# A change to a kernel

A Trainium2 kernel in raw Bass. Each change is traced through the code before it is run; then its result is given, and at the end why.

## The inputs

From the reference program:

~~~python
kernel_name = 'mk_vit_tower_d1_tok_img1024_r4_246456'
~~~

The reference program's inputs, by name, type and shape:

~~~text
x: float32 [64, 96, 96, 3]
L0_tok_W_proj: float32 [256, 768]
L0_tok_b_proj: float32 [256]
L0_tok_pos_emb: float32 [36, 256]
L0_attn_Wq: float32 [256, 1024]
L0_attn_Wk: float32 [256, 1024]
L0_attn_Wv: float32 [256, 1024]
L0_attn_Wb: float32 [256, 8]
L0_attn_Wa: float32 [256, 8]
L0_attn_Wo: float32 [1024, 256]
L0_attn_ln1_w: float32 [256]
L0_attn_ln1_b: float32 [256]
L0_attn_ln2_w: float32 [256]
L0_attn_ln2_b: float32 [256]
L0_attn_W1: float32 [256, 1024]
L0_attn_b1: float32 [1024]
L0_attn_W2: float32 [1024, 256]
L0_attn_b2: float32 [256]
L0_ffn_norm_w: float32 [256]
L0_ffn_router_w: float32 [256, 8]
L0_ffn_w1: float32 [8, 256, 512]
L0_ffn_w3: float32 [8, 256, 512]
L0_ffn_w2: float32 [8, 512, 256]
~~~

## The kernel

This version passes the check below. Parts that the changes do not touch are left out, as marked.

~~~python
from contextlib import ExitStack
import concourse.bass as bass
from concourse import mybir
ALU = mybir.AluOpType
ACT = mybir.ActivationFunctionType
F32 = mybir.dt.float32
F16 = mybir.dt.float16
U32 = mybir.dt.uint32
AX_X = mybir.AxisListType.X
IMAGES = 64
SEQ = 36
D = 256
PATCH = 768
H, DK = 8, 128
F = 1024
E, FE = 8, 512
UNIT_IMAGES = 8
UNITS = IMAGES // UNIT_IMAGES
UT = UNIT_IMAGES * SEQ
TPU = 3
TT = UT // TPU
TILES = UNITS * TPU
KD = D // 128
KP = PATCH // 128
BATCH_IMAGES = 128 // H
BATCHES = IMAGES // BATCH_IMAGES
GROUPS = [(0, 3), (3, 3), (6, 2)]
EPS = 1e-5
LOOPS = 2
L2_EPS = 1e-6
WS = 64.0
OS = 16.0
QS = 256.0
ONE = 1
# ... lines 35 to 41 stand in the diff
    "weights0": "loaded0 loaded1 hi_done lo_done consts made".split(),
    "weights1": "loaded0 loaded1 hi_done lo_done consts made".split(),
}
for _r in range(1, LOOPS + 1):
    SEMAPHORES[f"moe{_r}"] = """sq_act sum_ready root_ready zn_ready zt_ready zt_hi zt_lo logit_ready shifted exp_ready
        order picked counted spread_ready spread_used places_ready gathered0 gathered1 gathered2 gathered3 xt_ready xt_hi
        xt_lo up1_ready up3_ready silu_ready g_ready gt_ready gt_hi gt_lo y_ready y_taken scattered0 scattered1 back0 back1
        used base_ready out_stored stored0 stored1""".split()
class Chain:
    def __init__(self, engine, sem, per_turn=0):
        self.engine, self.sem, self.per_turn, self.n = engine, sem, per_turn, 0
        self.base = 0
    def turn(self, base):
        self.base, self.n = base, 0
    def link(self, ins):
# ... lines 57 to 62 stand in the diff
    return [(hi_a, hi_b), (lo_a, hi_b), (hi_a, lo_b)]
def load_weights(nc, ctx, m, jobs):
    with ExitStack() as own:
        stage = [own.enter_context(nc.sbuf_tensor(f"w{m.round}_stage{i}", [128, 2048], F32)) for i in range(2)]
        loaded0, loaded1, hi_done, lo_done, consts, made = m.sems[f"weights{m.round}"]
        loaded = [loaded0, loaded1]
        pieces = []
        for src, hi, lo, n in jobs:
            for a in range(0, n, 2048):
                b = min(n, a + 2048)
                pieces.append((src[:, a:b], hi[:, a:b], lo[:, a:b], b - a))
        block = own.enter_context(nc.Block())
        @block.sync
        def _(sp):
            for t, (src, _, _, n) in enumerate(pieces):
                if t >= 2:
                    sp.wait_ge(lo_done, t - 1)
                sp.dma_start(stage[t % 2][:, 0:n], src).then_inc(loaded[t % 2], 16)
            if m.first:
                for phase, names in SEMAPHORES.items():
                    for name, s in zip(names, m.sems[phase]):
                        if not phase.startswith("weights") and not name.startswith(DMA_SEMAPHORES):
                            sp.sem_inc(s, ONE)
# ... lines 86 to 89 left out
        def _(act):
            for t, (_, hi, _, n) in enumerate(pieces):
                act.wait_ge(loaded[t % 2], 16 * (t // 2 + 1))
                nc.scalar.activation(hi, stage[t % 2][:, 0:n], ACT.Copy, scale=WS).then_inc(hi_done, 1)
        @block.vector
        def _(dve):
            for t, (_, hi, lo, n) in enumerate(pieces):
                dve.wait_ge(hi_done, t + 1)
                nc.vector.scalar_tensor_tensor(lo, stage[t % 2][:, 0:n], WS, hi, ALU.mult, ALU.subtract).then_inc(lo_done, 1)
# ... lines 99 to 103 left out
        else:
            @block.gpsimd
            def _(pool):
                nc.gpsimd.memset(m.ident[:], 0.0).then_inc(made, 1)
                nc.gpsimd.memset(m.head_ones[:], 0.0).then_inc(made, 1)
                nc.gpsimd.memset(m.minus_half[:], -0.5).then_inc(made, 1)
                pool.wait_ge(made, 3)
                nc.gpsimd.affine_select(out=m.ident[:], in_=m.ident[:], compare_op=ALU.not_equal, fill=1.0,
                                        base=0, pattern=[[-1, 128]], channel_multiplier=1).then_inc(made, 1)
                nc.gpsimd.affine_select(out=m.head_ones[:], in_=m.head_ones[:], compare_op=ALU.not_equal, fill=1.0,
                                        base=0, pattern=[[-1, H], [1, H]], channel_multiplier=0).then_inc(made, 1)
# ... lines 115 to 121 left out
def route_constants(nc, pool, m, made):
# ... lines 123 to 127 left out
    nc.gpsimd.iota(m.expert_no[:], [[1, E]], base=0, channel_multiplier=0, **exact).then_inc(made, 1)
    nc.gpsimd.iota(m.by128[:], [[128, IMAGES * SEQ // 128]], base=0, channel_multiplier=0, **exact).then_inc(made, 1)
    nc.gpsimd.iota(m.tile_no[:], [[1, SLOT_TILES]], base=0, channel_multiplier=0, **exact).then_inc(made, 1)
    nc.gpsimd.iota(m.row_no[:], [[1, 128]], base=0, channel_multiplier=0, **exact).then_inc(made, 1)
    nc.gpsimd.iota(m.name_of[:], [[1, 2], [2 * TT, TILES]], base=1, channel_multiplier=2, **exact).then_inc(made, 1)
    nc.gpsimd.iota(m.spare_row[:], [[128, SLOT_TILES]], base=2 * IMAGES * SEQ, channel_multiplier=1, **exact).then_inc(made, 1)
    pool.wait_ge(made, 10)
    nc.gpsimd.affine_select(out=m.earlier[:], in_=m.earlier[:], compare_op=ALU.is_gt, fill=0.0, base=0,
                            pattern=[[1, TT]], channel_multiplier=-1).then_inc(made, 1)
    nc.gpsimd.affine_select(out=m.not_first[:], in_=m.not_first[:], compare_op=ALU.is_gt, fill=0.0, base=0,
                            pattern=[[0, E], [1, TILES]], channel_multiplier=0).then_inc(made, 1)
    pool.wait_ge(made, 12)
def normalise(nc, dve, chain, m, src, dst, turn, k):
    nc.vector.memset(m.carry[:], 0.0)
    for j in range(TPU):
        ins = nc.vector.bn_stats(m.stats[:, j, :], src(j))
    chain.link(ins)
    nc.vector.memset(m.carry[:], 0.0)
    for j in range(TPU):
        ins = nc.vector.bn_aggr(m.mv[:, j, :], m.stats[:, j, :])
    chain.link(ins)
    nc.vector.tensor_scalar(m.vareps[:], m.mv[:, :, 1], EPS, None, ALU.add).then_inc(m.var_ready, 1)
    dve.wait_ge(m.root_ready, ONE + turn * m.roots_per_turn + k)
    for j in range(TPU):
        ins = nc.vector.tensor_scalar(dst(j), src(j), m.mv[:, j, 0:1], m.rstd[:, j:j + 1], ALU.subtract, ALU.mult)
    chain.link(ins)
def roots(nc, pool, m, turns, per_turn):
    with nc.gpsimd.Fori(0, turns) as u:
        for k in range(per_turn):
            pool.wait_ge(m.var_ready, ONE + u * per_turn + (k + 1))
            nc.gpsimd.tensor_tensor(m.rstd[0:TT, :], m.vareps[0:TT, :], m.minus_half[0:TT, 0:TPU],
                                    ALU.pow).then_inc(m.root_ready, 1)
def phase_tokens(nc, m):
    with ExitStack() as own:
        def sb(name, shape, dt):
            return own.enter_context(nc.sbuf_tensor(f"t{m.round}_" + name, shape, dt))
        (x_loaded, x_hi, x_lo, tok_ready, tok_taken, m.var_ready, m.root_ready, n_ready, nt_ready, nt_hi, nt_lo,
         order) = m.sems["tokens"]
# ... lines 166 to 170 left out
        LINKS = 8
# ... lines 172 to 174 left out
        def _(sp):
            sp.dma_start(xin[:], m.x[0]).then_inc(x_loaded, 16)
            with nc.sync.Fori(1, UNITS) as u:
# ... lines 178 to 182 left out
        def _(act):
# ... lines 184 to 191 left out
            with nc.scalar.Fori(0, UNITS - 1) as u:
# ... lines 193 to 199 left out
        def _(pe):
# ... lines 201 to 221 left out
            with nc.tensor.Fori(0, UNITS - 1) as u:
# ... lines 223 to 226 left out
        def _(dve):
            chain = Chain(dve, order)
            def split_x(u):
                dve.wait_ge(x_hi, ONE + u + 1)
                dve.wait_ge(tok_ready, ONE + u)
                nc.vector.tensor_tensor(xl[:], xin[:], xh[:], ALU.subtract).then_inc(x_lo, 1)
            def norms(u):
                chain.turn(ONE + u * LINKS)
                dve.wait_ge(tok_ready, ONE + u + 1)
                nc.vector.scalar_tensor_tensor(m.h[:, u, :], tok_ps, 1.0 / WS, m.pos[:], ALU.mult, ALU.add).then_inc(tok_taken, 1)
                dve.wait_ge(tok_taken, ONE + u + 1)
                hv = lambda j: m.h[:, u, j * D:(j + 1) * D]
                nv = lambda j: m.n1[:, u, j * D:(j + 1) * D]
                chain.link(nc.vector.tensor_tensor(m.h[:, u, :], m.h[:, u, :], m.bproj[:], ALU.add))
                normalise(nc, dve, chain, m, hv, nv, u, 1)
                dve.wait_ge(nt_ready, ONE + u)
                normalise(nc, dve, chain, m, nv, lambda j: n_tok[:, j, :], u, 2)
                for j in range(TPU):
                    ins = nc.vector.tensor_tensor(n_tok[:, j, :], n_tok[:, j, :], m.ln1_w[:], ALU.mult)
                chain.link(ins)
                for j in range(TPU):
                    ins = nc.vector.tensor_tensor(n_tok[:, j, :], n_tok[:, j, :], m.ln1_b[:], ALU.add)
                ins.then_inc(n_ready, 1)
                assert chain.n == LINKS, chain.n
            def split_nt(u):
                dve.wait_ge(nt_hi, ONE + u + 1)
                nc.vector.tensor_tensor(m.nt_lo[:, u, :, :], nt_ps, m.nt_hi[:, u, :, :], ALU.subtract).then_inc(nt_lo, 1)
            split_x(0)
            with nc.vector.Fori(0, UNITS - 1) as u:
                split_x(u + 1)
                norms(u)
                split_nt(u)
            norms(UNITS - 1)
# ... lines 260 to 266 stand in the diff
            return own.enter_context(nc.sbuf_tensor("g_" + name, shape, dt))
        qks = [sb(f"qks{p}", [128, 2, UT], F32) for p in range(2)]
        sq = [sb(f"sq{p}", [128, UT], F32) for p in range(2)]
        gsb = [sb(f"gsb{p}", [128, 4, UNIT_IMAGES // 2, 2 * SEQ], F32) for p in range(2)]
        qn_sb = sb("qn_sb", [H, UT], F32)
        ba_sb = sb("ba_sb", [2 * H, UT], F32)
        gram = sb("gram", [128, SEQ, 2 * SEQ], F32)
        gate = sb("gate", [128, 2, SEQ], F32)
        qn, norm2, rk = sb("qn", [128, SEQ], F32), sb("norm2", [128, 2, SEQ], F32), sb("rk", [128, 2, SEQ], F32)
        beta_k = sb("beta_k", [128, SEQ], F32)
        pool_carry = sb("pool_carry", [128, 1], F32)
# ... lines 278 to 289 stand in the diff
            def project(u, h):
                p = h % 2
                pe.wait_ge(qk_act, ONE + u * H + max(h - 1, 0))
                for c, (whi, wlo) in enumerate([(m.wq_hi, m.wq_lo), (m.wk_hi, m.wk_lo)]):
                    terms = [t for k in range(KD) for t in passes(
                        whi[:, k * H * DK + h * DK:k * H * DK + (h + 1) * DK],
                        wlo[:, k * H * DK + h * DK:k * H * DK + (h + 1) * DK],
                        m.nt_hi[:, u, k, :], m.nt_lo[:, u, k, :])]
                    for i, (a, b) in enumerate(terms):
                        last = nc.tensor.matmul(m.ps[:, 2 * p + c, 0:UT], a, b, start=(i == 0), stop=(i == len(terms) - 1))
                last.then_inc(qk_ready, 1)
            def products(u, h):
                p = h % 2
                qh, ql = m.qk_hi[p], m.qk_lo[p]
                pe.wait_ge(qk_hi, ONE + u * H + h + 1)
                pe.wait_ge(qk_lo, ONE + u * H + h + 1)
                pe.wait_ge(gram_taken, ONE + u * H + max(h - 1, 0))
                for i in range(UNIT_IMAGES):
                    out = m.ps[64 * (i % 2):64 * (i % 2) + 64, 4 + p, (i // 2) * 72:(i // 2) * 72 + 72]
                    k0 = UT + i * SEQ
                    kh, kl = qh[:, k0:k0 + 64], ql[:, k0:k0 + 64]
                    rh = qh[:, 0:2 * UT].rearrange("p (c t) -> p c t", c=2)[:, :, i * SEQ:(i + 1) * SEQ]
                    rl = ql[:, 0:2 * UT].rearrange("p (c t) -> p c t", c=2)[:, :, i * SEQ:(i + 1) * SEQ]
                    for n, (a, b) in enumerate(passes(kh, kl, rh, rl)):
                        last = nc.tensor.matmul(out, a, b, start=(n == 0), stop=(n == 2))
                last.then_inc(gram_ready, 1)
                pe.wait_ge(sq_ready, ONE + u * H + h + 1)
                nc.tensor.matmul(m.ps[0:H, 6, 0:UT], m.head_ones[:, h, :], sq[p][:], start=(h == 0),
                                 stop=(h == H - 1)).then_inc(sq_used, 1)
            with nc.tensor.Fori(0, UNITS) as u:
# ... lines 320 to 322 left out
                    m.nt_hi[:, u, k, :], m.nt_lo[:, u, k, :])]
                for i, (a, b) in enumerate(terms):
                    last = nc.tensor.matmul(m.ps[0:2 * H, 7, 0:UT], a, b, start=(i == 0), stop=(i == len(terms) - 1))
                last.then_inc(small_ready, 1)
                project(u, 0)
                for h in range(1, H):
                    project(u, h)
                    products(u, h - 1)
                products(u, H - 1)
        @block.scalar
        def _(act):
            def take(u, h, first):
                if h % 4 == 0 and not first:
                    act.wait_ge(stored[h // 4], u * 128)
                act.wait_ge(gram_ready, ONE + u * H + h + 1)
                nc.scalar.activation(gsb[h // 4][:, h % 4, :, :].rearrange("p c n -> p (c n)"),
                                     m.ps[:, 4 + h % 2, 0:PAIRS * 72], ACT.Copy).then_inc(gram_taken, 1)
            def unit(u, first):
                act.wait_ge(small_ready, ONE + u + 1)
                if not first:
                    act.wait_ge(small_stored, u * 48)
                nc.scalar.activation(ba_sb[:], m.ps[0:2 * H, 7, 0:UT], ACT.Sigmoid, scale=1.0 / WS).then_inc(small_taken, 1)
                for h in range(H):
                    p = h % 2
                    act.wait_ge(qk_ready, ONE + u * H + h + 1)
                    act.wait_ge(qk_lo, ONE + u * H + max(h - 1, 0))
                    act.wait_ge(sq_ready, ONE + u * H + max(h - 1, 0))
                    nc.scalar.activation(qks[p][:], m.ps[:, 2 * p:2 * p + 2, 0:UT], ACT.Silu, scale=1.0 / WS).then_inc(qk_act, 1)
                    act.wait_ge(qk_act, ONE + u * H + h + 1)
                    act.wait_ge(gram_ready, ONE + u * H + max(h - 1, 0))
                    nc.scalar.activation(m.qk_hi[p][:, 0:2 * UT].rearrange("p (c t) -> p c t", c=2), qks[p][:], ACT.Copy).then_inc(qk_hi, 1)
                    if h > 0:
                        take(u, h - 1, first)
                take(u, H - 1, first)
                act.wait_ge(sq_used, ONE + u * H + H)
                nc.scalar.activation(qn_sb[:], m.ps[0:H, 6, 0:UT], ACT.Copy).then_inc(small_taken, 1)
            unit(0, True)
            with nc.scalar.Fori(1, UNITS) as u:
                unit(u, False)
        @block.gpsimd
        def _(pool):
            def square(b, slot):
                n, h = b * SLOTS + slot, slot % H
                pool.wait_ge(qk_act, ONE + n + 1)
                pool.wait_ge(sq_used, ONE + b * SLOTS + (H if slot >= H else 0) + max(h - 1, 0))
                nc.gpsimd.tensor_tensor(sq[h % 2][:], qks[h % 2][:, 0, :], qks[h % 2][:, 0, :], ALU.mult).then_inc(sq_ready, 1)
            def decays(b):
                pool.wait_ge(loaded, 64 * b + 64)
                nc.gpsimd.tensor_tensor(pool_carry[:], m.minus_half[:, 0:1], m.minus_half[:, 0:1], ALU.mult)
                nc.gpsimd.affine_select(out=mask_alpha[:], in_=gate[:, 1, :].unsqueeze(1).to_broadcast([128, SEQ, SEQ]),
                                        compare_op=ALU.is_gt, fill=0.0, base=0, pattern=[[-1, SEQ], [1, SEQ]],
                                        channel_multiplier=0).then_inc(masks, 1)
            def inverse_roots(b):
                pool.wait_ge(sums, ONE + b + 1)
                nc.gpsimd.tensor_tensor(rk[:].rearrange("p c t -> p (c t)"), norm2[:].rearrange("p c t -> p (c t)"),
                                        m.minus_half[:], ALU.pow).then_inc(inv, 1)
                pool.wait_ge(inv, ONE + 2 * b + 1)
                nc.gpsimd.tensor_tensor(beta_k[:], gate[:, 0, :], rk[:, 0, :], ALU.mult).then_inc(inv, 1)
            def starts(b):
                pool.wait_ge(inv, ONE + 2 * b + 2)
                nc.gpsimd.tensor_tensor(pool_carry[:], m.minus_half[:, 0:1], m.minus_half[:, 0:1], ALU.mult)
                nc.gpsimd.affine_select(out=mask_beta[:], in_=beta_k[:].unsqueeze(2).to_broadcast([128, SEQ, SEQ]),
                                        compare_op=ALU.is_equal, fill=0.0, base=0, pattern=[[-1, SEQ], [1, SEQ]],
                                        channel_multiplier=0).then_inc(masks, 1)
            def scale(b, c):
                part = gram[:, :, SEQ:2 * SEQ] if c == 0 else gram[:, :, 0:SEQ]
                nc.gpsimd.tensor_tensor(part, part, rk[:, c, :].unsqueeze(1).to_broadcast([128, SEQ, SEQ]), ALU.mult).then_inc(scaled, 1)
            def batch(b, solve):
                for slot in range(SLOTS):
                    square(b, slot)
                    if solve:
                        if slot == FIRST - 3:
                            decays(b - 1)
                            inverse_roots(b - 1)
                        if slot == FIRST - 2:
                            starts(b - 1)
                            scale(b - 1, 0)
                        if slot == FIRST - 1:
                            scale(b - 1, 1)
            batch(0, False)
            with nc.gpsimd.Fori(1, BATCHES) as b:
                batch(b, True)
            decays(BATCHES - 1)
            inverse_roots(BATCHES - 1)
            starts(BATCHES - 1)
            scale(BATCHES - 1, 0)
            scale(BATCHES - 1, 1)
        @block.vector
        def _(dve):
            chain = Chain(dve, order)
            flat = lambda a: a.rearrange("p s t -> p (s t)")
            def low(b, slot):
                n, h, p = b * SLOTS + slot, slot % H, slot % 2
                dve.wait_ge(qk_hi, ONE + n + 1)
                dve.wait_ge(gram_ready, ONE + b * SLOTS + (H if slot >= H else 0) + max(h - 1, 0))
                nc.vector.tensor_tensor(m.qk_lo[p][:, 0:2 * UT].rearrange("p (c t) -> p c t", c=2), qks[p][:],
                                        m.qk_hi[p][:, 0:2 * UT].rearrange("p (c t) -> p c t", c=2), ALU.subtract).then_inc(qk_lo, 1)
            def squares(b):
                chain.turn(ONE + b * LINKS)
                dve.wait_ge(loaded, 64 * b + 64)
                diag = flat(gram[:])[:, SEQ:SEQ + (SEQ - 1) * (2 * SEQ + 1) + 1:2 * SEQ + 1]
                chain.link(nc.vector.tensor_scalar(norm2[:, 0, :], diag, L2_EPS, None, ALU.add))
                nc.vector.tensor_scalar(norm2[:, 1, :], qn[:], L2_EPS, None, ALU.add).then_inc(sums, 1)
            def matrices(b):
                dve.wait_ge(masks, ONE + 2 * b + 2)
# ... lines 428 to 441 stand in the diff
            def batch(b, solve):
                for slot in range(SLOTS):
                    low(b, slot)
                    if solve:
                        if slot == FIRST - 3:
                            squares(b - 1)
                        if slot == FIRST - 1:
                            matrices(b - 1)
                        if slot >= FIRST:
                            todo, k = SLOTS - FIRST, slot - FIRST
                            for i in range((SEQ - 1) * k // todo, (SEQ - 1) * (k + 1) // todo):
                                column(SEQ - 1 - i)
                if solve:
                    finish(b - 1)
            batch(0, False)
            with nc.vector.Fori(1, BATCHES) as b:
                batch(b, True)
            squares(BATCHES - 1)
            matrices(BATCHES - 1)
            for s in range(SEQ - 1, 0, -1):
                column(s)
            finish(BATCHES - 1)
        @block.sync
        def _(sp):
            def store_small(u):
                sp.wait_ge(small_taken, ONE + 2 * u + 1)
                settle(sp, small_taken)
                for c, dst in enumerate([m.beta_d, m.alpha_d]):
                    sp.dma_start(dst[u].rearrange("i h t -> h i t"),
                                 ba_sb[c * H:(c + 1) * H, :].rearrange("h (i t) -> h i t", t=SEQ)).then_inc(small_stored, 16)
            def store_grams(u):
                for b in range(2):
                    sp.wait_ge(gram_taken, ONE + u * H + 4 * b + 4)
                    settle(sp, gram_taken)
                    for par in range(2):
                        dst = m.gram_d[u].rearrange("(c par) h s n -> par h s c n", par=2)
                        for hh in range(4):
                            sp.dma_start(dst[par, 4 * b + hh], gsb[b][64 * par:64 * par + SEQ, hh, :, :]).then_inc(stored[b], 16)
                sp.wait_ge(small_taken, ONE + 2 * u + 2)
                settle(sp, small_taken)
                sp.dma_start(m.qn_d[u].rearrange("i h t -> h i t"),
                             qn_sb[:].rearrange("h (i t) -> h i t", t=SEQ)).then_inc(small_stored, 16)
            def load_batch(b):
                sp.wait_ge(small_stored, 96 * b + 96)
                sp.wait_ge(stored[0], 256 * b + 256)
                sp.wait_ge(stored[1], 256 * b + 256)
                settle(sp, stored[1])
                sp.dma_start(gate[:, 0, :], m.beta_b[b]).then_inc(loaded, 16)
                sp.dma_start(gate[:, 1, :], m.alpha_b[b]).then_inc(loaded, 16)
                sp.dma_start(qn[:], m.qn_b[b]).then_inc(loaded, 16)
                sp.dma_start(gram[:], m.gram_b[b]).then_inc(loaded, 16)
            def store_batch(b):
                dst = m.w_b[b]
# ... lines 495 to 500 stand in the diff
                    store_grams(2 * b + v)
            store_units(0)
# ... lines 503 to 510 stand in the diff
        def sb(name, shape, dt):
            return own.enter_context(nc.sbuf_tensor(f"m{m.round}_" + name, shape, dt))
        (w_loaded, v_ready, v_act, v_hi, v_lo, o_ready, o_hi, o_lo, wo_ready, x2_taken, n_ready, nt_ready, nt_hi, nt_lo,
         a_ready, a_act, a_hi, a_lo, y_ready, y_taken, order, m.var_ready, m.root_ready) = m.sems["mix"]
        m.roots_per_turn = 2
        vs = sb("vs", [128, 2, 512], F32)
        v_h = [sb(f"v_h{g}", [128, 1024], F16) for g in range(3)]
        v_l = [sb(f"v_l{g}", [128, 1024], F16) for g in range(3)]
        ot_h, ot_l = sb("ot_h", [128, H, UT], F16), sb("ot_l", [128, H, UT], F16)
        x2 = sb("x2", [TT, TPU * D], F32)
        n_tok = sb("n_tok", [TT, TPU, D], F32)
        ht_h, ht_l = sb("ht_h", [128, KD, UT], F16), sb("ht_l", [128, KD, UT], F16)
        a_s = [sb(f"a_s{p}", [128, UT], F32) for p in range(2)]
        at_h, at_l = sb("at_h", [128, F // 128, UT], F16), sb("at_l", [128, F // 128, UT], F16)
        tok_ps = m.ps[0:TT, 4:6, :].rearrange("p b n -> p (b n)")[:, 0:TPU * D]
        nt_ps = m.ps[:, 6:8, 0:UT]
        FC = F // 128
        VH = len(GROUPS) * 2
        LINKS = 9
        block = own.enter_context(nc.Block())
        @block.sync
        def _(sp):
            with nc.sync.Fori(0, UNITS) as u:
# ... lines 534 to 543 left out
        def _(pe):
# ... lines 545 to 584 left out
            def feed(u, mixed):
# ... lines 586 to 595 left out
                for f in range(FC):
                    if f == 0:
                        pe.wait_ge(o_hi, ONE + mixed * H)
                        pe.wait_ge(o_lo, ONE + mixed * H)
# ... lines 600 to 618 left out
            with nc.tensor.Fori(0, UNITS - 1) as u:
# ... lines 620 to 626 left out
        def _(act):
            def values(u):
                for t in range(VH):
# ... lines 630 to 633 left out
                    nc.scalar.activation(vs[0:rows, half, :], m.ps[0:rows, half, :], ACT.Silu, scale=1.0 / WS).then_inc(v_act, 1)
# ... lines 635 to 638 left out
            def heads(u):
                act.wait_ge(wo_ready, ONE + u)
                for h in range(H):
                    act.wait_ge(o_ready, ONE + u * H + h + 1)
                    nc.scalar.activation(ot_h[:, h, :], m.ps[:, 2 + h % 2, 0:UT], ACT.Copy, scale=OS / QS).then_inc(o_hi, 1)
            def feed(u):
# ... lines 645 to 648 left out
                for f in range(FC):
                    act.wait_ge(a_ready, ONE + u * FC + f + 1)
                    act.wait_ge(a_lo, ONE + u * FC + max(f - 1, 0))
                    nc.scalar.activation(a_s[f % 2][:], m.ps[:, 2 + f % 2, 0:UT], ACT.Gelu, scale=1.0 / WS,
# ... lines 653 to 657 left out
            with nc.scalar.Fori(0, UNITS - 1) as u:
# ... lines 659 to 663 left out
        def _(dve):
            chain = Chain(dve, order)
            def values(u):
                for t in range(VH):
# ... lines 668 to 670 left out
                    nc.vector.tensor_tensor(v_l[g][0:rows, half * 512:half * 512 + 512], vs[0:rows, half, :],
                                            v_h[g][0:rows, half * 512:half * 512 + 512], ALU.subtract).then_inc(v_lo, 1)
            def heads(u):
                for h in range(H):
                    dve.wait_ge(o_hi, ONE + u * H + h + 1)
                    nc.vector.scalar_tensor_tensor(ot_l[:, h, :], m.ps[:, 2 + h % 2, 0:UT], OS / QS, ot_h[:, h, :],
                                                   ALU.mult, ALU.subtract).then_inc(o_lo, 1)
            def second_norm(u):
                chain.turn(ONE + u * LINKS)
                dve.wait_ge(wo_ready, ONE + u + 1)
                nc.vector.scalar_tensor_tensor(x2[:], tok_ps, 1.0 / (WS * OS), m.n1[:, u, :], ALU.mult, ALU.add).then_inc(x2_taken, 1)
                dve.wait_ge(x2_taken, ONE + u + 1)
                normalise(nc, dve, chain, m, lambda j: x2[:, j * D:(j + 1) * D], lambda j: n_tok[:, j, :], u, 1)
                for j in range(TPU):
                    ins = nc.vector.tensor_tensor(n_tok[:, j, :], n_tok[:, j, :], m.ln2_w[:], ALU.mult)
                chain.link(ins)
                for j in range(TPU):
                    ins = nc.vector.tensor_tensor(n_tok[:, j, :], n_tok[:, j, :], m.ln2_b[:], ALU.add)
                ins.then_inc(n_ready, 1)
                chain.link(nc.vector.tensor_tensor(m.h[:, u, :], m.h[:, u, :], x2[:], ALU.add))
                for j in range(TPU):
                    ins = nc.vector.tensor_tensor(m.h[:, u, j * D:(j + 1) * D], m.h[:, u, j * D:(j + 1) * D], m.b2[:], ALU.add)
                chain.link(ins)
            def feed(u):
                dve.wait_ge(nt_hi, ONE + u + 1)
                nc.vector.tensor_tensor(ht_l[:], nt_ps, ht_h[:], ALU.subtract).then_inc(nt_lo, 1)
                for f in range(FC):
                    dve.wait_ge(a_hi, ONE + u * FC + f + 1)
                    nc.vector.tensor_tensor(at_l[:, f, :], a_s[f % 2][:], at_h[:, f, :], ALU.subtract).then_inc(a_lo, 1)
                dve.wait_ge(y_ready, ONE + u + 1)
                nc.vector.scalar_tensor_tensor(m.h[:, u, :], tok_ps, 1.0 / WS, m.h[:, u, :], ALU.mult, ALU.add).then_inc(y_taken, 1)
# ... lines 702 to 704 left out
                assert chain.n == LINKS, chain.n
            values(0)
            heads(0)
            with nc.vector.Fori(0, UNITS - 1) as u:
# ... lines 709 to 718 left out
def phase_moe(nc, m, last_round):
    sems = m.sems[f"moe{m.round}"]
    with ExitStack() as own:
        def sb(name, shape, dt):
            return own.enter_context(nc.sbuf_tensor(f"e{m.round}_" + name, shape, dt))
        (sq_act, sum_ready, root_ready, zn_ready, zt_ready, zt_hi, zt_lo, logit_ready, shifted, exp_ready, order, picked, counted,
         spread_ready, spread_used, places_ready, gathered0, gathered1, gathered2, gathered3, xt_ready, xt_hi, xt_lo,
         up1_ready, up3_ready, silu_ready, g_ready, gt_ready, gt_hi, gt_lo, y_ready, y_taken, scattered0, scattered1,
         back0, back1, used, base_ready, out_stored, stored0, stored1) = sems
        gathered, scattered, back, zn_stored = [gathered0, gathered1, gathered2, gathered3], [scattered0, scattered1], [back0, back1], [stored0, stored1]
# ... lines 729 to 736 left out
        total, inv, den = sb("total", [TT, TILES], F32), sb("inv", [TT, TILES], F32), sb("den", [TT, TILES], F32)
# ... lines 738 to 747 left out
        tiles, upto, before = sb("tiles", [TT, E], F32), sb("upto", [TT, E], F32), sb("before", [TT, E], F32)
# ... lines 749 to 774 left out
        def _(sp):
            with nc.sync.Fori(0, UNITS // 2) as i:
# ... lines 777 to 792 left out
        def _(pool):
            pool.wait_ge(sum_ready, 1 + ONE)
            nc.gpsimd.tensor_tensor(rms[:], ssv[:], m.minus_half[0:TT, 0:TILES], ALU.pow).then_inc(root_ready, 1)
# ... lines 796 to 817 left out
        def expert_loop(engine, body):
            body(0, 0, None, True, True)
            body(1, 1, None, True, True)
            with engine.Fori(1, (Q - 3) // 2) as i:
# ... lines 822 to 827 left out
        def _(pe):
# ... lines 829 to 865 left out
            def rows_over(q, buf, nth):
                pe.wait_ge(gathered[buf], nth * 16 + 16)
                pe.wait_ge(xt_hi, q + ONE)
                pe.wait_ge(xt_lo, q + ONE)
                for k in range(KD):
                    last = nc.tensor.transpose(m.ps[:, XT, k * 128:(k + 1) * 128], xs[buf][:, k * 128:(k + 1) * 128], m.ident[:])
# ... lines 872 to 918 left out
            with nc.tensor.Fori(0, (Q - 3) // 4) as i:
# ... lines 920 to 925 left out
        def _(act):
            for u in range(UNITS):
                last = nc.scalar.activation(scratch[2][:], m.n1[:, u, 2 * D:3 * D], ACT.Square, accum_out=ss[:, u * TPU + 2:u * TPU + 3])
# ... lines 929 to 940 left out
            def gated(q, p):
                act.wait_ge(up1_ready, q + (1 + ONE))
                nc.scalar.activation(si[p][:], m.ps[:, 2 * p, :], ACT.Silu, scale=1.0 / WS).then_inc(silu_ready, 1)
# ... lines 944 to 957 left out
        def _(dve):
            chain = Chain(dve, order)
            chain.turn(ONE)
            for u in range(UNITS):
                for j in range(2):
                    z = m.n1[:, u, j * D:(j + 1) * D]
                    ins = nc.vector.scalar_tensor_tensor(scratch[j][:], z, 1.0, z, ALU.mult, ALU.mult,
                                                         accum_out=ss[:, u * TPU + j:u * TPU + j + 1])
                chain.link(ins)
            dve.wait_ge(sq_act, UNITS + ONE)
            nc.vector.tensor_scalar(ssv[:], ss[:], 1.0 / D, RMS_EPS, ALU.mult, ALU.add).then_inc(sum_ready, 1)
            dve.wait_ge(root_ready, 1 + ONE)
            def normed(u):
# ... lines 971 to 974 left out
                for j in range(TPU):
                    ins = nc.vector.scalar_tensor_tensor(stage[b][:, j, :], m.n1[:, u, j * D:(j + 1) * D],
                                                         rms[:, u * TPU + j:u * TPU + j + 1], m.norm_w[:], ALU.mult, ALU.mult)
                ins.then_inc(zn_ready, 1)
            normed(0)
            for u in range(UNITS):
# ... lines 981 to 983 left out
                nc.vector.tensor_tensor(zt_l[u % 2][:], m.ps[:, 2 * (u % 2):2 * (u % 2) + 2, 0:UT], zt_h[u % 2][:], ALU.subtract).then_inc(zt_lo, 1)
            dve.wait_ge(logit_ready, UNITS + ONE)
            chain.link(nc.vector.tensor_scalar(flat(logit[:]), log_ps, 1.0 / WS, None, ALU.mult))
            for t in range(TILES):
                ins = nc.vector.max(top[:, t, :], logit[:, t, :])
            chain.link(ins)
            for t in range(TILES):
                ins = nc.vector.max_index(index[:, t, :], top[:, t, :], logit[:, t, :])
            chain.link(ins)
            chain.link(nc.vector.tensor_copy(pick[:], index[:, :, 0:2]))
            for c in range(2):
                ins = nc.vector.tensor_tensor(mask[c][:], pick[:, :, c].unsqueeze(1).to_broadcast([TT, E, TILES]),
                                              m.expert_no[:].unsqueeze(2).to_broadcast([TT, E, TILES]), ALU.is_equal)
            chain.link(ins)
            nc.vector.tensor_tensor(both[:], mask[0][:], mask[1][:], ALU.add).then_inc(picked, 1)
            nc.vector.tensor_tensor(ex[:], logit[:], top[:, :, 0:1].to_broadcast([TT, TILES, E]), ALU.subtract).then_inc(shifted, 1)
            dve.wait_ge(counted, 1 + ONE)
            chain.link(nc.vector.tensor_copy(flat(counts[:]), cnt_ps))
            chain.link(nc.vector.tensor_tensor_scan(flat(running[:]), flat(m.not_first[:]), flat(counts[:]), 0.0, ALU.mult, ALU.add))
            n_e = running[:, :, TILES - 1]
            chain.link(nc.vector.tensor_tensor(more[:], n_e.unsqueeze(2).to_broadcast([TT, E, TPE]),
                                               m.by128[:].unsqueeze(1).to_broadcast([TT, E, TPE]), ALU.is_gt))
            chain.link(nc.vector.tensor_reduce(tiles[:], more[:], AX_X, ALU.add))
            chain.link(nc.vector.tensor_tensor_scan(upto[:], m.ones_row[:], tiles[:], 0.0, ALU.mult, ALU.add))
            chain.link(nc.vector.tensor_tensor(before[:], upto[:], tiles[:], ALU.subtract))
            chain.link(nc.vector.tensor_scalar(before[:], before[:], 128.0, None, ALU.mult))
            chain.link(nc.vector.tensor_tensor(flat(place[:]), pre_ps, flat(running[:]), ALU.add))
            chain.link(nc.vector.tensor_tensor(place[:], place[:], counts[:], ALU.subtract))
            chain.link(nc.vector.tensor_tensor(place[:], place[:], before[:].unsqueeze(2).to_broadcast([TT, E, TILES]), ALU.add))
            for c in range(2):
                chain.link(nc.vector.tensor_tensor(chosen[:], mask[c][:], place[:], ALU.mult))
# ... lines 1015 to 1020 left out
            for n, (c, t0) in enumerate(STEPS):
                if n >= 2:
                    dve.wait_ge(spread_used, n - 1 + ONE)
                nc.vector.tensor_tensor(at_row[n % 2][:], m.row_no[:].unsqueeze(1).to_broadcast([TT, TC, 128]),
                                        row_f[:, c, t0:t0 + TC].unsqueeze(2).to_broadcast([TT, TC, 128]), ALU.is_equal)
                chain.link(nc.vector.tensor_tensor(at_tile[n % 2][:], m.tile_no[:].unsqueeze(1).to_broadcast([TT, TC, Q]),
                                                   tile_f[:, c, t0:t0 + TC].unsqueeze(2).to_broadcast([TT, TC, Q]), ALU.is_equal))
                nc.vector.tensor_tensor(at_tile[n % 2][:], at_tile[n % 2][:], m.name_of[:, c, t0:t0 + TC].unsqueeze(2).to_broadcast([TT, TC, Q]),
                                        ALU.mult).then_inc(spread_ready, 1)
            shape = [1, SLOT_TILES, E]
            chain.link(nc.vector.tensor_tensor(past[:], m.tile_no[0:1].unsqueeze(2).to_broadcast(shape),
                                               upto[0:1].unsqueeze(1).to_broadcast(shape), ALU.is_ge))
# ... lines 1033 to 1041 left out
            chain.link(nc.vector.tensor_tensor(empty[:], empty[:], m.spare_row[:], ALU.mult))
# ... lines 1043 to 1046 left out
            chain.link(nc.vector.reciprocal(inv[:], total[:]))
            for c in range(2):
                chain.link(nc.vector.tensor_tensor(chosen[:].rearrange("p e t -> p t e"), ex[:], mask[c][:].rearrange("p e t -> p t e"), ALU.mult))
                chain.link(nc.vector.tensor_reduce(score[:, c, :], chosen[:].rearrange("p e t -> p t e"), AX_X, ALU.add))
                chain.link(nc.vector.tensor_tensor(score[:, c, :], score[:, c, :], inv[:], ALU.mult))
            chain.link(nc.vector.scalar_tensor_tensor(den[:], score[:, 0, :], GATE_EPS, score[:, 1, :], ALU.add, ALU.add))
            chain.link(nc.vector.reciprocal(den[:], den[:]))
            for c in range(2):
                chain.link(nc.vector.tensor_tensor(gate[c][:], score[:, c, :], den[:], ALU.mult))
            def rows_in(q, p):
                dve.wait_ge(xt_hi, q + (1 + ONE))
                nc.vector.tensor_tensor(xt_l[p][:], m.ps[:, XT, 0:D], xt_h[p][:], ALU.subtract).then_inc(xt_lo, 1)
            def gated(q, p):
                dve.wait_ge(silu_ready, q + (1 + ONE))
                dve.wait_ge(up3_ready, q + (1 + ONE))
                nc.vector.scalar_tensor_tensor(g[p][:], m.ps[:, 2 * p + 1, :], 1.0 / WS, si[p][:], ALU.mult, ALU.mult).then_inc(g_ready, 1)
            def body(q, p, i, more_rows, more_up):
# ... lines 1064 to 1066 left out
                nc.vector.tensor_tensor(gt_l[:], m.ps[:, GT, :], gt_h[:], ALU.subtract).then_inc(gt_lo, 1)
# ... lines 1068 to 1072 left out
                nc.vector.tensor_scalar(ys[p][:], m.ps[:, Y, 0:D], 1.0 / WS, None, ALU.mult).then_inc(y_taken, 1)
# ... lines 1074 to 1079 left out
            for u in range(UNITS):
                dve.wait_ge(back[u % 2], 16 * (u // 2 + 1))
                for c in range(2):
                    for j in range(TPU):
                        z = total_out[:, u, j * D:(j + 1) * D]
                        ins = nc.vector.scalar_tensor_tensor(z, yb[u % 2][:, j, c, :], gate[c][:, u * TPU + j:u * TPU + j + 1], z, ALU.mult, ALU.add)
                    if c == 0:
                        chain.link(ins)
                    else:
                        ins.then_inc(used, 1)
# ... lines 1090 to 1092 left out
def build(nc, a, out):
    ctx = ExitStack()
    with ctx:
        m = Memory()
        m.out = out
        def sb(name, shape, dt):
            return ctx.enter_context(nc.sbuf_tensor(name, shape, dt))
        m.x = a["x"]
        m.round = 0
        m.sems = {k: [ctx.enter_context(nc.semaphore(f"{k}_{n}")) for n in names] for k, names in SEMAPHORES.items()}
        m.ps = ctx.enter_context(nc.psum_tensor("ps", [128, 8, 512], F32))
        m.ident, m.minus_half = sb("ident", [128, 128], F32), sb("minus_half", [128, 2 * SEQ], F32)
# ... lines 1105 to 1113 left out
        batch = "(b v) i h t -> b (v i h) t"
        m.gram_b = m.gram_d.rearrange("(b v) i h s n -> b (v i h) s n", v=2)
        m.w_b = m.w_d.rearrange("(b v) i h s n -> b (v i h) s n", v=2)
        m.beta_b, m.alpha_b, m.qn_b = (t.rearrange(batch, v=2) for t in (m.beta_d, m.alpha_d, m.qn_d))
        with ExitStack() as att:
            def sa(name, shape, dt):
                return att.enter_context(nc.sbuf_tensor(name, shape, dt))
# ... lines 1121 to 1148 left out
        with ExitStack() as moe:
            def sm(name, shape, dt):
                return moe.enter_context(nc.sbuf_tensor(name, shape, dt))
# ... lines 1152 to 1210 left out
~~~

## The check

Each version is built for the chip and then run in the instruction-level simulator with its race detector on. The run must end, and the outputs must be finite and agree with the reference within bounds. A version can fail by a data race, a semaphore race, a deadlock, NaN or inf, wrong values, a read of memory that it has not written, or a refusal by the build. The simulator fills memory that was never written with NaN and refuses most reads of bytes that still belong to an earlier tile.

## Change 1, to the kernel above

~~~diff
--- before.py
+++ after.py
@@ -35,7 +35,7 @@
 DMA_SEMAPHORES = ("gathered", "scattered", "back", "stored", "out_stored", "small_stored", "w_stored", "w_loaded", "x_loaded", "loaded")
 SEMAPHORES = {
     "grams": """qk_ready qk_act qk_hi qk_lo sq_ready sq_used gram_ready gram_taken small_ready small_taken sums inv masks
-        scaled order mixed stored0 stored1 small_stored loaded w_stored""".split(),
+        scaled order built mixed w_free stored0 stored1 small_stored loaded w_stored""".split(),
     "tokens": """x_loaded x_hi x_lo tok_ready tok_taken var_ready root_ready n_ready nt_ready nt_hi nt_lo order""".split(),
     "mix": """w_loaded v_ready v_act v_hi v_lo o_ready o_hi o_lo wo_ready x2_taken n_ready nt_ready nt_hi nt_lo
         a_ready a_act a_hi a_lo y_ready y_taken order var_ready root_ready""".split(),
@@ -57,6 +57,10 @@
         self.n += 1
         ins.then_inc(self.sem, 1)
         self.engine.wait_ge(self.sem, self.base + self.n)
+    def behind(self, ins):
+        self.n += 1
+        ins.then_inc(self.sem, 1)
+        self.engine.wait_ge(self.sem, self.base + self.n - 1)
 def settle(engine, sem):
     engine.wait_ge(sem, 0)
 def passes(hi_a, lo_a, hi_b, lo_b):
@@ -260,7 +264,7 @@
             split_nt(UNITS - 1)
 def phase_grams(nc, m):
     (qk_ready, qk_act, qk_hi, qk_lo, sq_ready, sq_used, gram_ready, gram_taken, small_ready, small_taken, sums, inv, masks,
-     scaled, order, mixed, stored0, stored1, small_stored, loaded, w_stored) = m.sems["grams"]
+     scaled, order, built, mixed, w_free, stored0, stored1, small_stored, loaded, w_stored) = m.sems["grams"]
     stored = [stored0, stored1]
     with ExitStack() as own:
         def sb(name, shape, dt):
@@ -278,12 +282,12 @@
         decay = sb("decay", [128, SEQ, SEQ], F32)
         mask_alpha, mask_beta = sb("mask_alpha", [128, SEQ, SEQ], F32), sb("mask_beta", [128, SEQ, SEQ], F32)
         at, wt = mask_alpha, mask_beta
-        prod = sb("prod", [128, SEQ * SEQ // 4], F32)
+        prod = [sb(f"prod{i}", [128, SEQ * SEQ // 8 + SEQ], F32) for i in range(2)]
         w_out = sb("w_out", [128, SEQ, 2 * SEQ], F16)
         PAIRS = UNIT_IMAGES // 2
         SLOTS = 2 * H
         FIRST = 6
-        LINKS = 5 + 2 * (SEQ - 1)
+        LINKS = 3 + 4 * (SEQ - 2) + 2 + 1
         block = own.enter_context(nc.Block())
         @block.tensor
         def _(pe):
@@ -428,14 +432,23 @@
                 chain.link(nc.vector.tensor_tensor_scan(flat(decay[:]), flat(mask_alpha[:]), flat(mask_beta[:]), 0.0, ALU.mult, ALU.add))
                 dve.wait_ge(scaled, ONE + 2 * b + 2)
                 chain.link(nc.vector.tensor_tensor(at[:], decay[:], gram[:, :, SEQ:2 * SEQ], ALU.mult))
-                chain.link(nc.vector.tensor_tensor(wt[:], decay[:], gram[:, :, 0:SEQ], ALU.mult))
+                nc.vector.tensor_tensor(wt[:], decay[:], gram[:, :, 0:SEQ], ALU.mult).then_inc(built, 1)
+                dve.wait_ge(built, ONE + b + 1)
             def column(s):
-                n = SEQ - s
-                share = prod[:, 0:s * n].rearrange("p (c t) -> p c t", t=n)
-                chain.link(nc.vector.tensor_tensor(share, wt[:, s, s:SEQ].unsqueeze(1).to_broadcast([128, s, n]),
-                                                   at[:, 0:s, s].unsqueeze(2).to_broadcast([128, s, n]), ALU.mult))
-                chain.link(nc.vector.tensor_tensor(wt[:, 0:s, s:SEQ], wt[:, 0:s, s:SEQ], share, ALU.subtract))
+                n, far = SEQ - s, s // 2
+                parts = [(prod[0], far, s), (prod[1], 0, far)] if far else [(prod[0], 0, s)]
+                link = chain.behind if far else chain.link
+                for buf, c0, c1 in parts:
+                    share = buf[:, 0:(c1 - c0) * n].rearrange("p (c t) -> p c t", t=n)
+                    link(nc.vector.tensor_tensor(share, wt[:, s, s:SEQ].unsqueeze(1).to_broadcast([128, c1 - c0, n]),
+                                                 at[:, c0:c1, s].unsqueeze(2).to_broadcast([128, c1 - c0, n]), ALU.mult))
+                for buf, c0, c1 in parts:
+                    share = buf[:, 0:(c1 - c0) * n].rearrange("p (c t) -> p c t", t=n)
+                    link(nc.vector.tensor_tensor(wt[:, c0:c1, s:SEQ], wt[:, c0:c1, s:SEQ], share, ALU.subtract))
+                if s == 2:
+                    dve.wait_ge(order, chain.base + chain.n)
             def finish(b):
+                dve.wait_ge(w_free, ONE + b)
                 chain.link(nc.vector.tensor_scalar(w_out[:, :, 0:SEQ], wt[:], QS, None, ALU.mult))
                 nc.vector.scalar_tensor_tensor(w_out[:, :, SEQ:2 * SEQ], wt[:], QS, w_out[:, :, 0:SEQ], ALU.mult, ALU.subtract).then_inc(mixed, 1)
                 assert chain.n == LINKS, chain.n
@@ -495,6 +508,7 @@
                 sp.wait_ge(mixed, ONE + b + 1)
                 sp.dma_start(dst, w_out[:]).then_inc(w_stored, 16)
                 sp.wait_ge(w_stored, 16 * b + 16)
+                sp.sem_inc(w_free, 1)
             def store_units(b):
                 for v in range(2):
                     store_small(2 * b + v)
@@ -503,8 +517,9 @@
             load_batch(0)
             with nc.sync.Fori(1, BATCHES) as b:
                 store_units(b)
+                sp.wait_ge(built, ONE + b)
+                load_batch(b)
                 store_batch(b - 1)
-                load_batch(b)
             store_batch(BATCHES - 1)
 def phase_mix(nc, m):
     with ExitStack() as own:
~~~

### Trace

1. The diff, hunk by hunk.
 - The semaphore table gains `built` and `w_free` in "grams".
 - `Chain.behind` increments, then waits for `base + n - 1`.
 - The unpacking in `phase_grams` gains both names, in the table's order.
 - `prod` [128, 324] becomes two buffers [128, 198]. `LINKS` becomes 3 + 4*34 + 2 + 1 = 142.
 - `matrices`: the `wt` product increments `built` instead of linking. `column` is split into two row halves. `finish` waits for `w_free`.
 - `store_batch` adds `sp.sem_inc(w_free, 1)`.
 - The sync loop waits for `built`, then runs `load_batch(b)`, and only then `store_batch(b - 1)`.

2. Do the new semaphores start at ONE? The `sem_inc(s, ONE)` loop skips names that start with an entry of `DMA_SEMAPHORES`. "built" and "w_free" start with none of them, so both begin at 1. The table totals 23 + 12 + 23 + 12 + 2*41 = 152 semaphores, under the 256 that the Trainium skill gives per NeuronCore in its overview, of which some are reserved.

3. Link count: `squares` 1, scan 1, `at` 1, which is 3. Columns s = 35..2 have far >= 1 and make 4 each, 34*4 = 136. Column 1 makes 2 and `finish` makes 1. The sum is 142, as asserted.

4. Size of `prod`: a share holds at most ceil(s/2)*(36-s). For s = 19 that is 10*17 = 170, for s = 17 it is 9*19 = 171, for s = 18 it is 162. All fit in 198. SBUF grows by (396 - 324)*4 = 288 bytes per partition.

5. Is the column pipeline ordered? Call the four instructions A1 (prod0, rows far..s), A2 (prod1, rows 0..far), B1 and B2. Each is issued only when the one two places before it is complete.
 - s = 35, far = 17. A1 follows the `built` wait, so `wt` is there. B1 needs A1: the wait after A2 covers it. B2 needs A2: the wait after B1 covers it. B1 and B2 write rows 17..34 and 0..16, disjoint.
 - s = 34. A1 reads row 34, written by B1 of s = 35, which the wait after B2 covers. It overwrites prod0, which that same B1 read. A2 overwrites prod1, and the wait after A1 covers the old B2.
 - s = 18, far = 9. A2 may still be reading row 18 while B1 writes rows 9..17, which are disjoint.
 - s = 2, far = 1. B1 writes row 1, B2 row 0, and `wait_ge(order, chain.base + chain.n)` drains both. Column 1 uses full links.
 The interleaved `low` touches neither `wt` nor `prod`. This part is ordered.

6. Can the `behind` wait be met by a wrong increment? Increments n-1 and n both come from VectorE, which the PSUM page of the Trainium skill describes as strict FIFO. Value n-1 therefore stands for instruction n-1. Nothing else increments `order` here.

7. `w_out`: `finish(b)` waits for 1 + b. `store_batch(b - 1)` raises `w_free` to 1 + b after its `w_stored` wait. `finish(0)` passes at 1. `mixed` for batch b cannot rise before `store_batch(b - 1)` is through, so that wait is unambiguous too.

8. Deadlock? In sync trip b, `built` for b-1 is raised by DVE at slot 5 of trip b. `finish(b-1)` needs `store_batch(b-2)`, which sits in sync trip b-1 and needs `mixed` of DVE trip b-1. Nothing closes a circle.

9. What does the early load overwrite? It writes `gate`, `qn` and `gram`. Pool's reads of `gate` precede `masks`, its in-place work on `gram` precedes `scaled`, and `qn` is read before `sums`. DVE waits for `masks` and `scaled` before it makes `wt`, and the chained `at` product is done as well. So `sp.wait_ge(built, ONE + b)` covers those three buffers.

10. What else hung on the old order? Formerly `load_batch(b)` came after `store_batch(b - 1)`, hence after `mixed` of b-1, hence after every column of b-1. Pool's `decays(b)` begins with `pool.wait_ge(loaded, 64 * b + 64)` and writes `mask_alpha`, and `at, wt = mask_alpha, mask_beta`. The columns of b-1 read `at`. After the change `loaded` still says that `built` of b-1 has been reached, but no longer that `mixed` of b-1 has. Is there another path?

11. Middle trips. `decays(1)` is called in pool trip b = 2 at slot 3, after `square(2, 3)`. That waits for `qk_act` of slot 3, and ACT waited there for `qk_lo` at ONE + u*H + 2, which is `low(2, 1)`. On DVE `low(2, 1)` follows `finish(0)`, so the columns of batch 0 are complete. `decays(2)` in trip 3 is ordered the same way behind `finish(1)`. `mask_beta` in `starts` comes later still. These trips close on the `qk_lo` wait.

12. Last trip. BATCHES = 64/16 = 4. After the pool loop comes `decays(3)`, directly after `square(3, 15)`. No square of a fourth batch stands before it. Its only wait is `loaded` >= 256, from `load_batch(3)` in sync trip 3.
 - That load waits for `store_units(3)` and `built` >= 4, which is batch 2.
 - `store_units(3)` needs `gram_taken` and `small_taken` of unit 7. These go back to PE's `gram_ready` and `sq_used`, and from there to `qk_lo`, at most `low(3, 15)`.
 - On DVE, after `low(3, 15)`, slot 15 still has k = 9: i from 35*9//10 = 31 to 34, that is columns 4, 3, 2 and 1 of batch 2, then `finish(2)`. `mixed` for batch 2 comes after those.
 - `store_batch(2)` is now behind the load, so `mixed` orders nothing for `decays(3)`.

13. The two accesses are therefore the affine_select in `decays(3)`, writing all of `mask_alpha`, and DVE's multiplies in columns 4..1 of batch 2, reading `at[:, c0:c1, s]`, the same bytes. No semaphore connects the end of those reads with the write. The pool_carry multiply in front is on the same engine and waits for nothing on DVE. In time, the stores and the load take microseconds of DMA and may well land after the columns, so the values could come out right. The order is missing all the same.

14. Does `inverse_roots(3)` or `starts(3)` have the same gap? `inverse_roots(3)` waits for `sums` of `squares(3)`, which DVE issues after `finish(2)`, and `starts` follows it through `inv`. `mask_beta` is safe. Only `mask_alpha` is exposed.

15. Weighing. The column pipeline, the counts, the space and the new handshakes hold. The single fault is the lost order between the columns of batch 2 and `decays(3)`, in the epilogue, because `loaded` no longer implies `mixed`. A detector that follows semaphore order should report it on any schedule; wrong values would need an unlikely timing. The forecast is a data race on `mask_alpha`/`at`.

Verdict before the run: it fails with a data race (chance of passing: 9 in 100).

### Result

The version failed with a data race.

~~~text
RaceCondition: Single-core race (core 0)
WRITE(g_mask_alpha) without proper synchronization with prior op READ(g_mask_alpha) which is DVE instruction #764, but this WRITE is only synchronized with DVE instructions through #763.
Prior Instruction I-2093 : DVE TensorTensor out=[dt.float32@g_prod0_set:[[198, 128], [1, 64]]] in=[dt.float32@g_mask_beta_set+148:[[1296, 128], [0, 2], [1, 32]], dt.float32@g_mask_alpha_set+76:[[1296, 128], [36, 2], [0, 32]]] op=AluOpType.mult  update:S[grams_order]++1
Current Instruction I-1418 :  PL TensorScalarAffineSelect out=[dt.float32@g_mask_alpha_set:[[1296, 128], [1, 1296]]] in=[R[Pool_zero], dt.float32@g_gate_set+36:[[72, 128], [0, 36], [1, 36]]] base=0 pattern=[[-1, 36], [1, 36]] channel_multiplier=0 compare_op=AluOpType.is_gt fill_value=nan  update:S[grams_masks]++1
~~~

## Trying a fix

Steps 12 and 13 found it. I-1418 is the `affine_select` of `decays(3)`; I-2093, DVE #764, is column 4's first multiply, since 76 = 2*36 + 4 and 148 = 4*36 + 4. Ordering through #763 stops short of it. `decays` must wait for `mixed`.

~~~diff
--- before.py
+++ after.py
@@ -373,4 +373,5 @@
             def decays(b):
                 pool.wait_ge(loaded, 64 * b + 64)
+                pool.wait_ge(mixed, ONE + b)
                 nc.gpsimd.tensor_tensor(pool_carry[:], m.minus_half[:, 0:1], m.minus_half[:, 0:1], ALU.mult)
                 nc.gpsimd.affine_select(out=mask_alpha[:], in_=gate[:, 1, :].unsqueeze(1).to_broadcast([128, SEQ, SEQ]),
~~~

`mixed` reaches ONE + b at the end of `finish(b - 1)`, after every column read of `at` and the last read of `wt`, so both mask writes are ordered. `decays(0)` passes at 1. The next increment needs `masks` from this same `decays`, so the count is unambiguous. `finish(b - 1)` needs nothing from `decays(b)`, so no circle closes. The early load stays. A hidden fault after this point is the remaining risk. Chance of passing: 92 in 100.

The patched version passed the check.

The pass confirms that ordering `decays` behind `mixed` removes the reported race, and shows no second fault. It was not run on a chip. The patch cures the fault: `mixed` rises only after the last reads of `at` and `wt`. The early load stays. What it gives up is that the last `affine_select` can no longer start during the previous batch's columns. That the write belongs to `decays(3)` is inferred from the code; the message prints no trip.

## Why change 1 failed

The rule that decides the case stands in the message: a write must be synchronized with the prior read. The Trainium skill's architecture overview calls unsynchronized concurrent access to one memory a real hazard.

Before the change, `load_batch(b)` came behind `store_batch(b - 1)`, so `loaded` implied `mixed` and with it the end of the columns. The wait for `built` replaces that order for the buffers loaded, but not for `at`. A chip is exposed too, though DMA time may hide it (not run).

The trace in hindsight. The forecast was right, and steps 12 and 13 decided it: the order from DVE ends at `low(3, 15)`, and the patched version passes once `mixed` supplies the rest.

One wording in step 12 is false: "No square of a fourth batch stands before it". Batch 3 is the fourth of four, and `square(3, 15)` does stand before it, as the same step says; the missing one is a fifth.

Step 13's remark that the load may well land after the columns, and step 15's that wrong values need an unlikely timing, are guesses that no run settles. The first result settles that the order is missing.

To carry over. When a load is moved ahead of a store in a queue, list every engine that waits on that load's semaphore and check each buffer it then overwrites, aliases such as `at` for `mask_alpha` included, also after the loop, where the next trip's waits are absent.
